# A change to a kernel

A Trainium2 kernel in raw Bass. Each change is traced through the code before it is run; then its result is given, and at the end why.

## The inputs

The reference program's inputs, by name, type and shape:

~~~text
x: float32 [1250, 512]
src: int32 [21250]
dst: int32 [21250]
L0_gnn_eps: float32 []
L0_gnn_W1: float32 [512, 1024]
L0_gnn_b1: float32 [1024]
L0_gnn_g1: float32 [1024]
L0_gnn_be1: float32 [1024]
L0_gnn_W2: float32 [1024, 512]
L0_gnn_b2: float32 [512]
L0_gnn_g2: float32 [512]
L0_gnn_be2: float32 [512]
L1_gnn_W1: float32 [512, 256]
L1_gnn_b1: float32 [256]
L1_gnn_W2: float32 [256, 512]
L1_gnn_b2: float32 [512]
~~~

## The kernel

This version passes the check below. Parts that the changes do not touch are left out, as marked.

~~~python
from contextlib import ExitStack
import concourse.bass as bass
from concourse import mybir
from concourse.alu_op_type import AluOpType as ALU
F32 = mybir.dt.float32
F32R = mybir.dt.float32r
BF16 = mybir.dt.bfloat16
I32 = mybir.dt.int32
ACT = mybir.ActivationFunctionType
AX_X = mybir.AxisListType.X
P = 128
EPS = 1e-5
BANK = 512
def cdiv(a, b):
    return -(-a // b)
def gnn_kernel(nc, x, src, dst, eps, w1, b1, g1, be1, w2, b2, g2, be2, lw1, lb1, lw2, lb2, out, at_spill):
    N, D = x.shape
    (E,) = src.shape
    H = w1.shape[1]
    L = lw1.shape[1]
    NT = cdiv(N, P)
    rows = [min(P, N - P * k) for k in range(NT)]
    DT, HT, LT = D // P, H // P, L // P
    WIN = 10
    NW = N // WIN
    RUN = 2 * P
    WG = 5
    NG = NW // WG
    KEYS = NT * WIN
    GCOLS = WG * KEYS
    ER = NW
    EC = E // ER
    assert N % WIN == 0 and NW % WG == 0 and E % ER == 0 and GCOLS <= BANK and NW <= P
    CH = [(0, 250), (250, 750), (750, 1250)]
    CHG = [5, 15, 25]
    assert CH[-1][1] == N and all(g * WG * WIN == c[1] for g, c in zip(CHG, CH))
    BT = HT + DT
    BIG = 4096.0
    ctx = ExitStack()
    with ctx:
        def sem(name):
            return ctx.enter_context(nc.semaphore(name))
        base = cdiv(nc.sbuf_base, 64) * 64
        KB = 1024
        R_X, R_X2, R_AT = base, base + 20 * KB, base + 60 * KB
        R_H0 = R_AT + cdiv(NT * N * 4, 64) * 64
        R_W = R_H0 + 2 * DT * N * 4
        R_HOT = R_W + 32 * KB
        R_MISC = R_HOT + 2 * cdiv(N * 4, 64) * 64
        cursor = [R_MISC]
        def at(name, shape, dt, offset):
            return nc.alloc_sbuf_tensor_at(name, shape, dt, offset=offset)
        def misc(name, shape, dt):
            n = 4 if dt != BF16 else 2
            for s in shape[1:]:
                n *= s
            o = cursor[0]
            cursor[0] += cdiv(n, 32) * 32
            return at(name, shape, dt, o)
# ... lines 60 to 64 left out
        AT = at("AT", [P, NT, N], F32R, R_AT)
# ... lines 66 to 78 left out
        lw2l = at("lw2l", [P, LT, D], F32R, R_H0 + DT * N * 4 + 12 * KB)
        lw1h = at("lw1h", [P, DT, L], F32R, R_HOT)
        lw1l = at("lw1l", [P, DT, L], F32R, R_HOT + 4 * KB)
        ATr = [at("ATr0", [P, 8, N], F32, R_X2), at("ATr1", [P, NT - 8, N], F32, R_W + 20 * KB)]
        A = at("A", [P, NT, N], F32R, R_AT)
        uh = at("uh", [P, NT, L], F32R, R_W)
        ul = at("ul", [P, NT, L], F32R, R_W + 10 * KB)
        vh = at("vh", [P, LT, N], F32R, R_H0)
# ... lines 87 to 92 left out
        TMP = [R_W]
        def tmp(name, shape, dt):
            o = TMP[0]
            TMP[0] += cdiv(shape[1] * 4, 32) * 32
            return at(name, shape, dt, o)
# ... lines 98 to 103 left out
        after = tmp("after", [P, NW], F32)
# ... lines 105 to 122 left out
        ident = misc("ident", [P, P], F32)
# ... lines 124 to 138 left out
        lb1h = misc("lb1h", [1, L], F32R)
        lb1l = misc("lb1l", [1, L], F32R)
        b2_all = misc("b2_all", [P, D], F32)
        deg = misc("deg", [P, NT], F32)
        deg1 = misc("deg1", [P, NT], F32)
        stats = misc("stats", [P, 18], F32)
        mv = misc("mv", [P, 2], F32)
# ... lines 146 to 152 left out
        u32 = misc("u32", [P, 2, L], F32)
        xth = at("xth", [P, 2, D], F32R, R_H0 + DT * N * 4)
        xtl = at("xtl", [P, 2, D], F32R, R_H0 + DT * N * 4 + 4 * KB)
        assert cursor[0] <= nc.sbuf_usable_end, (cursor[0], nc.sbuf_usable_end)
        ps = ctx.enter_context(nc.psum_tensor("ps", [P, 8, BANK], F32))
        dst_in, prev_in, src_in, eps_in_s, par_in, lb1_in, b2_in = (
            sem(n) for n in ("dst_in", "prev_in", "src_in", "eps_in_s", "par_in", "lb1_in", "b2_in"))
        x_in, w1_in, w2_in, lw_in, x_again = (sem(n) for n in ("x_in", "w1_in", "w2_in", "lw_in", "x_again"))
        spilled, AT_in, stored = sem("spilled"), sem("AT_in"), sem("stored")
        prev_set, const, ident_set = sem("prev_set"), sem("const"), sem("ident_set")
        dve = sem("dve")
        pool = sem("pool")
# ... lines 165 to 169 left out
        hot, built, AT_set = sem("hot"), sem("built"), sem("AT_set")
        gen_hot, gen_used, gen_sum, gen_copied = (
            sem(n) for n in ("gen_hot", "gen_used", "gen_sum", "gen_copied"))
        h0_sum, h0h_set, h0l_set = sem("h0_sum"), sem("h0h_set"), sem("h0l_set")
        z_sum, var_set, std_set, aff_set, act_set = (
            sem(n) for n in ("z_sum", "var_set", "std_set", "aff_set", "act_set"))
        a1h_set, a1l_set, a1l_last, w2h_set, w2l_set, deg_set = (
            sem(n) for n in ("a1h_set", "a1l_set", "a1l_last", "w2h_set", "w2l_set", "deg_set"))
        lwh_set, lwl_set = sem("lwh_set"), sem("lwl_set")
        h2_T, ln_var, ln_std_s, ln_aff, x1_set, x1_T, xth_set, xtl_set = (
            sem(n) for n in ("h2_T", "ln_var", "ln_std_s", "ln_aff", "x1_set", "x1_T", "xth_set", "xtl_set"))
        u_sum, u32_set, uh_set, ul_set, loops_set, A_T, A_set = (
            sem(n) for n in ("u_sum", "u32_set", "uh_set", "ul_set", "loops_set", "A_T", "A_set"))
        v_sum, vh_set, vl_set, base_set = sem("v_sum"), sem("vh_set"), sem("vl_set"), sem("base_set")
        y_sum, r2_set, ln2_var, ln2_std, ln2_aff, out_set = (
            sem(n) for n in ("y_sum", "r2_set", "ln2_var", "ln2_std", "ln2_aff", "out_set"))
        full = P * (N // P)
        def zbank(t, n):
            return 2 + 3 * (t % 2) + n
        def a1(part, kt):
            return part[kt // (HT // 2)][:, kt % (HT // 2), :]
        def atr(k):
            return ATr[0][:, k, :] if k < 8 else ATr[1][:, k - 8, :]
        NI = len(CH) * DT
        units = [(c * DT + d, k) for c in range(len(CH)) for d in range(DT) for k in range(NT)]
        per = DT * NT
# ... lines 196 to 204 left out
        def _(sp):
            sp.dma_start(dst_i[0:ER, :], dst.rearrange("(p f) -> p f", p=ER)).then_inc(dst_in, 16)
            sp.wait_ge(prev_set, 1)
            with nc.allow_non_contiguous_dma("one column of the edge rows"):
                sp.dma_start(prev_i[1:ER, :], dst.rearrange("(p f) -> p f", p=ER)[0:ER - 1, EC - 1:EC]
                             ).then_inc(prev_in, 16)
            half = NT // 2
            sp.dma_start(xs[:, 0:half, :], x[0:half * P, :].rearrange("(t p) d -> p t d", p=P)).then_inc(x_in, 16)
            sp.dma_start(xs[:, half:NT - 1, :], x[half * P:full, :].rearrange("(t p) d -> p t d", p=P)
                         ).then_inc(x_in, 16)
            sp.dma_start(xs[0:rows[-1], NT - 1, :], x[full:N, :]).then_inc(x_in, 16)
            sp.dma_start(src_i[0:ER, :], src.rearrange("(p f) -> p f", p=ER)).then_inc(src_in, 16)
            sp.dma_start(b2_all[:, :], lb2.rearrange("(o d) -> o d", o=1).broadcast_to([P, D])).then_inc(b2_in, 16)
            sp.dma_start(lb1r[:, :], lb1.rearrange("(o d) -> o d", o=1)).then_inc(lb1_in, 16)
            sp.wait_ge(xh_set, NT)
            sp.wait_ge(xl_set, NT)
            sp.dma_start(w1s[:, :, :], w1.rearrange("(k p) n -> p k n", p=P)).then_inc(w1_in, 16)
            sp.wait_ge(w1h_set, 1)
            sp.wait_ge(w1l_set, DT)
            sp.dma_start(w2s[:, :, :], w2.rearrange("(k p) n -> p k n", p=P)).then_inc(w2_in, 16)
            sp.wait_ge(AT_set, NG)
            sp.dma_start(at_spill, AT[:, :, :].bitcast(F32).rearrange("p k n -> p (k n)")).then_inc(spilled, 16)
            sp.wait_ge(z_sum, HT)
            sp.dma_start(lws[:, :, :], lw1.rearrange("(k p) n -> p k n", p=P)).then_inc(lw_in, 16)
            sp.dma_start(lw2s[:, :, :], lw2.rearrange("(k p) n -> p k n", p=P)).then_inc(lw_in, 16)
            sp.wait_ge(w2h_set, HT)
            sp.wait_ge(w2l_set, HT)
            sp.dma_start(xs[:, 0:NT - 1, :], x[0:full, :].rearrange("(t p) d -> p t d", p=P)).then_inc(x_again, 16)
            sp.dma_start(xs[0:rows[-1], NT - 1, :], x[full:N, :]).then_inc(x_again, 16)
            sp.wait_ge(z_sum, BT)
            sp.wait_ge(spilled, 16)
            sp.dma_start(ATr[0][:, :, :], at_spill[:, 0:8 * N].rearrange("p (k n) -> p k n", n=N)).then_inc(AT_in, 16)
            sp.dma_start(ATr[1][:, :, :], at_spill[:, 8 * N:NT * N].rearrange("p (k n) -> p k n", n=N)
                         ).then_inc(AT_in, 16)
            for k in range(NT):
                sp.wait_ge(out_set, k + 1)
                sp.dma_start(out[P * k:P * k + rows[k], :], xs[0:rows[k], k, :]).then_inc(stored, 16)
            sp.wait_ge(stored, 16 * NT)
            sp.wait_ge(src_in, 16)
        @block.gpsimd
        def _(pl):
            n = [0]
            def link(ins):
                n[0] += 1
                ins.then_inc(pool, 1)
                pl.wait_ge(pool, n[0])
# ... lines 251 to 270 left out
            nc.gpsimd.indirect_dma_start(run_s[0:NW, :], None, src.rearrange("(e o) -> e o", o=1),
                                         bass.IndirectOffsetOnAxis(ap=start_i[0:NW, :], axis=0)).then_inc(run_s_in, 16)
            for k in range(NT):
                pl.wait_ge(xh_set, k + 1)
                nc.gpsimd.tensor_tensor(xl[0:rows[k], k, :], xs[0:rows[k], k, :],
                                        xh[0:rows[k], k, :].bitcast(F32), ALU.subtract).then_inc(xl_set, 1)
            pl.wait_ge(w1h_set, 1)
            for d in range(DT):
                nc.gpsimd.tensor_tensor(wl[:, :, d * P:d * P + P], w1s[:, d, :].rearrange("p (m c) -> p m c", c=P),
                                        wh[:, :, d * P:d * P + P].bitcast(F32), ALU.subtract).then_inc(w1l_set, 1)
            for t in range(HT):
                pl.wait_ge(w2h_set, t + 1)
                nc.gpsimd.tensor_tensor(wl[:, t, :], w2s[:, t, :], wh[:, t, :].bitcast(F32),
                                        ALU.subtract).then_inc(w2l_set, 1)
                if t < HT - 1:
                    pl.wait_ge(a1h_set, t + 1)
                    nc.gpsimd.tensor_tensor(a1(a1l, t), a32[t % 2][:, :], a1(a1h, t).bitcast(F32),
                                            ALU.subtract).then_inc(a1l_set, 1)
            pl.wait_ge(lwh_set, 3)
            nc.gpsimd.tensor_tensor(lw1l[:, :, :], lws[:, :, :], lw1h[:, :, :].bitcast(F32),
                                    ALU.subtract).then_inc(lwl_set, 1)
            nc.gpsimd.tensor_tensor(lw2l[:, :, :], lw2s[:, :, :], lw2h[:, :, :].bitcast(F32),
                                    ALU.subtract).then_inc(lwl_set, 1)
            nc.gpsimd.tensor_tensor(lb1l[:, :], lb1r[:, :], lb1h[:, :].bitcast(F32),
                                    ALU.subtract).then_inc(lwl_set, 1)
            def loops(k):
                s = atr(k)[0:rows[k], P * k:P * k + rows[k]]
                nc.gpsimd.tensor_tensor(s, s, ident[0:rows[k], 0:rows[k]], ALU.add).then_inc(loops_set, 1)
            def u_low(k):
                pl.wait_ge(uh_set, k + 1)
                nc.gpsimd.tensor_tensor(ul[0:rows[k], k, :], u32[0:rows[k], k % 2, :],
                                        uh[0:rows[k], k, :].bitcast(F32), ALU.subtract).then_inc(ul_set, 1)
            for k in range(NT):
                u_low(k)
                if k == 3:
                    pl.wait_ge(AT_in, 32)
                    for j in range(NT):
                        loops(j)
        @block.scalar
        def _(act):
            for r, (v, t) in enumerate(((b1, HT), (g1, HT), (be1, HT), (b2, DT), (g2, DT), (be2, DT))):
                r0 = r * HT if r < 3 else 3 * HT + (r - 3) * DT
                act.dma_start(par_r[r0:r0 + t, :], v.rearrange("(t p) -> t p", p=P)).then_inc(par_in, 16)
            act.dma_start(eps_in[:, :], eps.rearrange("(o d) -> o d", o=1).broadcast_to([P, 1])).then_inc(eps_in_s, 16)
            for k in range(NT):
                if k == 0 or k == NT // 2 or k == NT - 1:
                    act.wait_ge(x_in, 48)
                nc.scalar.activation(xh[0:rows[k], k, :], xs[0:rows[k], k, :], ACT.Copy).then_inc(xh_set, 1)
            def group_out(g):
                act.wait_ge(built, g + 1)
                nc.scalar.activation(
                    AT[:, :, g * WG * WIN:(g + 1) * WG * WIN].rearrange("p k (w d) -> p k w d", w=WG),
                    ps[:, g % 2, 0:GCOLS].rearrange("p (w k d) -> p k w d", w=WG, k=NT), ACT.Copy
                ).then_inc(AT_set, 1)
            def h0_high(i):
                c, d = divmod(i, DT)
                c0, c1 = CH[c]
                act.wait_ge(h0_sum, i + 1)
                nc.scalar.activation(h0h[:, d, c0:c1], ps[:, 2 + i % 6, 0:c1 - c0], ACT.Copy).then_inc(h0h_set, 1)
# ... lines 330 to 351 left out
            def affine(t):
                act.wait_ge(var_set, t + 1)
                nc.scalar.activation(std[:, :], mv[:, 1:2], ACT.Sqrt, bias=epsc[:, :]).then_inc(std_set, 1)
                act.wait_ge(aff_set, t + 1)
                o = a32[t % 2][:, :] if t < HT else h2[:, t - HT, :]
                if t < HT and t >= 2:
                    act.wait_ge(a1l_set, t - 1)
                if t == HT:
                    act.wait_ge(z_sum, HT)
                z0 = zbank(t, 0)
                n0 = CH[0][1]
                nc.scalar.activation(o[:, 0:n0], ps[:, z0, 0:n0], ACT.Relu, bias=col[:, 3:4],
                                     scale=col[:, 2:3]).then_inc(act_set, 1)
                nc.scalar.activation(o[:, n0:N].rearrange("p (b c) -> p b c", b=2),
                                     ps[:, z0 + 1:z0 + 3, 0:(N - n0) // 2], ACT.Relu, bias=col[:, 3:4],
                                     scale=col[:, 2:3]).then_inc(act_set, 1)
            def w2_high(t):
                act.wait_ge(z_sum, t + 1)
                if t == 0:
                    act.wait_ge(w2_in, 16)
                nc.scalar.activation(wh[:, t, :], w2s[:, t, :], ACT.Copy).then_inc(w2h_set, 1)
            for t in range(HT):
                affine(t)
                if t == 0:
                    act.wait_ge(h0_sum, NI)
                if t == HT // 2:
                    act.wait_ge(spilled, 16)
                    act.wait_ge(deg_set, 1)
                act.wait_ge(act_set, 2 * t + 2)
                nc.scalar.activation(a1(a1h, t), a32[t % 2][:, :], ACT.Copy).then_inc(a1h_set, 1)
                w2_high(t)
            act.wait_ge(lw_in, 32)
            act.wait_ge(lb1_in, 16)
            act.wait_ge(a1l_set, HT - 1)
            act.wait_ge(a1l_last, 1)
            nc.scalar.activation(lw1h[:, :, :], lws[:, :, :], ACT.Copy).then_inc(lwh_set, 1)
            nc.scalar.activation(lw2h[:, :, :], lw2s[:, :, :], ACT.Copy).then_inc(lwh_set, 1)
            nc.scalar.activation(lb1h[:, :], lb1r[:, :], ACT.Copy).then_inc(lwh_set, 1)
            for t in range(HT, BT):
                affine(t)
            def ln_root(k):
                act.wait_ge(ln_var, k + 1)
                r = rows[k]
                nc.scalar.activation(ln_std[0:r, k % 2:k % 2 + 1], ln_mv[0:r, k % 2, 1:2], ACT.Sqrt,
                                     bias=epsc[0:r, :]).then_inc(ln_std_s, 1)
            def ln_apply(k):
                act.wait_ge(ln_aff, k + 1)
                r = rows[k]
                nc.scalar.activation(xs[0:r, k, :], xs[0:r, k, :], ACT.Identity, bias=ln_r[0:r, k % 2, 1:2],
                                     scale=ln_r[0:r, k % 2, 0:1]).then_inc(x1_set, 1)
            def xt_high(k):
                r = rows[k]
                act.wait_ge(x1_T, k + 1)
                if k == 0:
                    act.wait_ge(lwl_set, 3)
                if k >= 2:
                    act.wait_ge(u_sum, k - 1)
                nc.scalar.activation(xth[:, k % 2, :].rearrange("p (d c) -> p d c", c=P)[:, :, 0:r],
                                     ps[:, 2 + k % 2, :].rearrange("p (d c) -> p d c", c=P)[:, :, 0:r],
                                     ACT.Copy).then_inc(xth_set, 1)
            def u_relu(k):
                r = rows[k]
                act.wait_ge(u_sum, k + 1)
                if k >= 2:
                    act.wait_ge(ul_set, k - 1)
                nc.scalar.activation(u32[0:r, k % 2, :], ps[0:r, 4 + k % 2, 0:L], ACT.Relu).then_inc(u32_set, 1)
                act.wait_ge(u32_set, k + 1)
                nc.scalar.activation(uh[0:r, k, :], u32[0:r, k % 2, :], ACT.Copy).then_inc(uh_set, 1)
            def A_out(j):
                kd, q = divmod(j, 3)
                act.wait_ge(A_T, j + 1)
                c0, c1 = q * BANK, min(N, (q + 1) * BANK)
                nc.scalar.activation(A[0:rows[kd], kd, c0:c1], ps[0:rows[kd], 6 + j % 2, 0:c1 - c0],
                                     ACT.Copy).then_inc(A_set, 1)
            for s in range(NT + 3):
                if 0 <= s - 1 < NT:
                    ln_apply(s - 1)
# ... lines 429 to 431 left out
                    xt_high(s - 2)
                if 0 <= s - 3 < NT:
                    u_relu(s - 3)
                if s >= 7:
                    for j in range(5 * (s - 7), 5 * (s - 6)):
                        A_out(j)
            for i in range(LT * len(CH)):
                m, c = divmod(i, len(CH))
                c0, c1 = CH[c]
                act.wait_ge(v_sum, i + 1)
                nc.scalar.activation(vh[:, m, c0:c1], ps[:, i, 0:c1 - c0], ACT.Copy).then_inc(vh_set, 1)
            def ln2_root(k):
                act.wait_ge(ln2_var, k + 1)
                r = rows[k]
                nc.scalar.activation(ln_std[0:r, k % 2:k % 2 + 1], ln_mv[0:r, k % 2, 1:2], ACT.Sqrt,
                                     bias=epsc[0:r, :]).then_inc(ln2_std, 1)
            def ln2_apply(k):
                act.wait_ge(ln2_aff, k + 1)
                r = rows[k]
                nc.scalar.activation(xs[0:r, k, :], xs[0:r, k, :], ACT.Identity, bias=ln_r[0:r, k % 2, 1:2],
                                     scale=ln_r[0:r, k % 2, 0:1]).then_inc(out_set, 1)
# ... lines 453 to 458 left out
        def _(v):
            n = [0]
            def link(ins):
                n[0] += 1
                ins.then_inc(dve, 1)
                v.wait_ge(dve, n[0])
# ... lines 465 to 509 left out
            def one_hots(g):
                if g >= 2:
                    v.wait_ge(built, g - 1)
                w = slice(g * WG, (g + 1) * WG)
                nc.vector.tensor_tensor(
                    hot_s[g % 2][:, :, :, :], iota2[:, None, :, :].broadcast_to([P, WG, P, 2]),
                    loT[:, w, None, :].broadcast_to([P, WG, P, 2]), ALU.is_equal).then_inc(hot, 1)
                nc.vector.tensor_tensor(
                    hot_k[g % 2][:, :, :, :], iota2[:, None, 0:KEYS, :].broadcast_to([P, WG, KEYS, 2]),
                    keyT[:, w, None, :].broadcast_to([P, WG, KEYS, 2]), ALU.is_equal).then_inc(hot, 1)
            def h0_low(i):
                c, d = divmod(i, DT)
                c0, c1 = CH[c]
                v.wait_ge(h0h_set, i + 1)
                nc.vector.tensor_tensor(h0l[:, d, c0:c1], ps[:, 2 + i % 6, 0:c1 - c0],
                                        h0h[:, d, c0:c1].bitcast(F32), ALU.subtract).then_inc(h0l_set, 1)
# ... lines 526 to 560 left out
            def batch_norm(t):
                v.wait_ge(z_sum, t + 1)
                if t == 0:
                    v.wait_ge(par_set, 1)
                i = t if t < HT else t + 2 * HT
                step = HT if t < HT else DT
                b, g, be = (par[:, i + j * step:i + j * step + 1] for j in range(3))
                for c, (c0, c1) in enumerate(CH):
                    link(nc.vector.bn_stats(stats[:, 6 * c:6 * c + 6], ps[:, zbank(t, c), 0:c1 - c0]))
                nc.vector.bn_aggr(mv[:, :], stats[:, :]).then_inc(var_set, 1)
                v.wait_ge(var_set, t + 1)
                link(nc.vector.tensor_tensor(col[:, 0:1], mv[:, 0:1], b, ALU.add))
                link(nc.vector.tensor_tensor(col[:, 1:2], b, col[:, 0:1], ALU.subtract))
                v.wait_ge(std_set, t + 1)
                link(nc.vector.reciprocal(rstd[:, :], std[:, :]))
                if t >= 1:
                    v.wait_ge(act_set, 2 * t)
                link(nc.vector.tensor_tensor(col[:, 2:3], rstd[:, :], g, ALU.mult))
                nc.vector.scalar_tensor_tensor(out=col[:, 3:4], in0=col[:, 1:2], scalar=col[:, 2:3], in1=be,
                                               op0=ALU.mult, op1=ALU.add).then_inc(aff_set, 1)
            degs = [0, 3, 6, 8, 10]
            for t in range(HT):
                batch_norm(t)
                if t < len(degs) - 1:
                    a, b = degs[t], degs[t + 1]
                    link(nc.vector.tensor_reduce(deg[:, a:b], AT[:, a:b, :].bitcast(F32), AX_X, ALU.add))
                    if t == len(degs) - 2:
                        nc.vector.tensor_scalar(deg1[:, :], deg[:, :], 1.0, None, ALU.add).then_inc(deg_set, 1)
            v.wait_ge(a1h_set, HT)
            nc.vector.tensor_tensor(a1(a1l, HT - 1), a32[(HT - 1) % 2][:, :], a1(a1h, HT - 1).bitcast(F32),
                                    ALU.subtract).then_inc(a1l_last, 1)
            for t in range(HT, BT):
                batch_norm(t)
            def ln_stats(k):
                r = rows[k]
                v.wait_ge(h2_T, k + 1)
                link(nc.vector.scalar_tensor_tensor(out=xs[0:r, k, :], in0=xs[0:r, k, :], scalar=2.0,
                                                    in1=ps[0:r, k % 2, :], op0=ALU.mult, op1=ALU.add))
                link(nc.vector.bn_stats(ln_s[0:r, k % 2, :], xs[0:r, k, :]))
                nc.vector.bn_aggr(ln_mv[0:r, k % 2, :], ln_s[0:r, k % 2, :]).then_inc(ln_var, 1)
            def ln_scale(k, root, done):
                r = rows[k]
                v.wait_ge(root, k + 1)
                link(nc.vector.reciprocal(ln_r[0:r, k % 2, 0:1], ln_std[0:r, k % 2:k % 2 + 1]))
                nc.vector.scalar_tensor_tensor(out=ln_r[0:r, k % 2, 1:2], in0=ln_mv[0:r, k % 2, 0:1], scalar=-1.0,
                                               in1=ln_r[0:r, k % 2, 0:1], op0=ALU.mult, op1=ALU.mult).then_inc(done, 1)
            def xt_low(k):
                r = rows[k]
                v.wait_ge(xth_set, k + 1)
                nc.vector.tensor_tensor(xtl[:, k % 2, :].rearrange("p (d c) -> p d c", c=P)[:, :, 0:r],
                                        ps[:, 2 + k % 2, :].rearrange("p (d c) -> p d c", c=P)[:, :, 0:r],
                                        xth[:, k % 2, :].rearrange("p (d c) -> p d c", c=P)[:, :, 0:r].bitcast(F32),
                                        ALU.subtract).then_inc(xtl_set, 1)
# ... lines 614 to 623 left out
            def base(k):
                r = rows[k]
                v.wait_ge(x1_T, k + 1)
                nc.vector.scalar_tensor_tensor(out=xs[0:r, k, :], in0=b2_all[0:r, :], scalar=deg1[0:r, k:k + 1],
                                               in1=xs[0:r, k, :], op0=ALU.mult, op1=ALU.add).then_inc(base_set, 1)
            v.wait_ge(b2_in, 16)
            v.wait_ge(deg_set, 1)
            for i in range(LT * len(CH)):
                for k in range(2 * i, min(NT, 2 * i + 2)):
                    base(k)
# ... lines 634 to 638 left out
            def ln2_stats(k):
                r = rows[k]
                v.wait_ge(y_sum, k + 1)
                v.wait_ge(base_set, k + 1)
                nc.vector.tensor_tensor(xs[0:r, k, :], ps[0:r, (6 + k) % 8, :], xs[0:r, k, :], ALU.add).then_inc(r2_set, 1)
                v.wait_ge(r2_set, k + 1)
                link(nc.vector.bn_stats(ln_s[0:r, k % 2, :], xs[0:r, k, :]))
                nc.vector.bn_aggr(ln_mv[0:r, k % 2, :], ln_s[0:r, k % 2, :]).then_inc(ln2_var, 1)
# ... lines 647 to 654 left out
        def _(pe):
# ... lines 656 to 670 left out
            def build(g):
                pe.wait_ge(hot, 2 * g + 2)
                if g >= 2:
                    pe.wait_ge(AT_set, g - 1)
                for w in range(WG):
                    for c in range(2):
                        last = mm(ps[:, g % 2, w * KEYS:(w + 1) * KEYS], hot_s[g % 2][:, w, :, c],
                                  hot_k[g % 2][:, w, :, c], start=(c == 0), stop=(c == 1))
                last.then_inc(built, 1)
            def aggregate(i, k):
                c, d = divmod(i, DT)
                c0, c1 = CH[c]
                r = rows[k]
                o = ps[:, 2 + i % 6, 0:c1 - c0]
                if k == 0:
                    pe.wait_ge(AT_set, CHG[c])
                    if i == 0:
                        pe.wait_ge(diag_set, 1)
                    if i >= 6:
                        pe.wait_ge(h0l_set, i - 5)
                if i == 0:
                    pe.wait_ge(xl_set, k + 1)
                ds = slice(d * P, d * P + P)
                a, b = max(c0, P * k), min(c1, P * k + r)
                parts = [(xh, AT[0:r, k, c0:c1], o), (xl, AT[0:r, k, c0:c1], o)]
                if a < b:
                    dc = slice(a - P * k, b - P * k)
                    oo = ps[:, 2 + i % 6, a - c0:b - c0]
                    parts += [(xh, diag_h[0:r, dc], oo), (xl, diag_h[0:r, dc], oo), (xh, diag_l[0:r, dc], oo)]
                for j, (part, rhs, oo) in enumerate(parts):
                    last = mm(oo, part[0:r, k, ds], rhs, start=(k == 0 and j == 0),
                              stop=(k == NT - 1 and j == len(parts) - 1), skip_group_check=True)
                if k == NT - 1:
                    last.then_inc(h0_sum, 1)
# ... lines 705 to 711 left out
            with pe.Else():
                with pe.Fori(0, NT) as h:
# ... lines 714 to 724 left out
                    for c, (c0, c1) in enumerate(CH):
                        last = mm(ps[:, 2 + c, 0:c1 - c0], gen_0[0:ER, 0:P], gen_0[0:ER, 0:c1 - c0], start=False,
                                  stop=True, skip_group_check=True)
                    last.then_inc(gen_sum, 1)
                for u in units[0:(len(CH) - 1) * per]:
                    aggregate(*u)
            for u in tail_units:
                aggregate(*u)
            pe.wait_ge(w1l_set, DT)
            for t in range(HT):
                if t >= 2:
                    pe.wait_ge(act_set, 2 * t - 2)
                for c, (c0, c1) in enumerate(CH):
                    if t == 0:
                        pe.wait_ge(h0l_set, max(DT * (c + 1), 7 + c))
                    for d in range(DT):
                        for j, (w, h) in enumerate(((wh, h0h), (wl, h0h), (wh, h0l))):
                            last = mm(ps[:, zbank(t, c), 0:c1 - c0], w[:, t, d * P:d * P + P], h[:, d, c0:c1],
                                      start=(d == 0 and j == 0), stop=(d == DT - 1 and j == 2))
                last.then_inc(z_sum, 1)
            for t in range(HT, BT):
                m = t - HT
                pe.wait_ge(act_set, 2 * t - 2)
                for k in range(HT):
                    if t == HT:
                        pe.wait_ge(w2l_set, k + 1)
                        if k < HT - 1:
# ... lines 752 to 756 left out
                            last = mm(ps[:, zbank(t, c), 0:c1 - c0], w[:, k, m * P:m * P + P],
                                      a1(a, k)[:, c0:c1], start=(k == 0 and j == 0),
                                      stop=(k == HT - 1 and j == 2))
                last.then_inc(z_sum, 1)
            def h2_rows(k):
                r = rows[k]
                if k == 0:
                    pe.wait_ge(act_set, 2 * BT)
                if k >= 2:
                    pe.wait_ge(ln_var, k - 1)
                for m in range(DT):
                    last = nc.tensor.transpose(ps[0:r, k % 2, m * P:m * P + P], h2[:, m, P * k:P * k + r], ident[:, :])
                last.then_inc(h2_T, 1)
            def x1_cols(k):
                r = rows[k]
                pe.wait_ge(x1_set, k + 1)
                if k >= 2:
                    pe.wait_ge(xtl_set, k - 1)
                for d in range(DT):
                    last = nc.tensor.transpose(ps[:, 2 + k % 2, d * P:d * P + r], xs[0:r, k, d * P:d * P + P],
                                               ident[0:r, 0:r])
                last.then_inc(x1_T, 1)
            def hidden(k):
                r = rows[k]
                pe.wait_ge(xtl_set, k + 1)
                if k == 0:
                    pe.wait_ge(lwl_set, 3)
                if k >= 2:
                    pe.wait_ge(u32_set, k - 1)
                o = ps[0:r, 4 + k % 2, 0:L]
                mm(o, one_r[:, 0:r], lb1h[:, :], start=True, stop=False)
                mm(o, one_r[:, 0:r], lb1l[:, :], start=False, stop=False)
                for d in range(DT):
                    for j, (xt, w) in enumerate(((xth, lw1h), (xtl, lw1h), (xth, lw1l))):
                        last = mm(o, xt[:, k % 2, d * P:d * P + r], w[:, d, :], start=False,
                                  stop=(d == DT - 1 and j == 2))
                last.then_inc(u_sum, 1)
            def A_rows(j):
                kd, q = divmod(j, 3)
                if j == 0:
                    pe.wait_ge(loops_set, NT)
                if j >= 2:
                    pe.wait_ge(A_set, j - 1)
                for hi in range(4 * q, min(NT, 4 * q + 4)):
                    o = (hi - 4 * q) * P
                    last = nc.tensor.transpose(ps[0:rows[kd], 6 + j % 2, o:o + rows[hi]],
                                               atr(hi)[0:rows[hi], P * kd:P * kd + rows[kd]],
                                               ident[0:rows[hi], 0:rows[hi]])
                last.then_inc(A_T, 1)
            for s in range(NT + 3):
                if s < NT:
                    h2_rows(s)
                if 0 <= s - 2 < NT:
                    x1_cols(s - 2)
                if 0 <= s - 3 < NT:
                    hidden(s - 3)
                if s >= 7:
                    for j in range(5 * (s - 7), 5 * (s - 6)):
                        A_rows(j)
            for m in range(LT):
                for c, (c0, c1) in enumerate(CH):
                    i = m * len(CH) + c
                    for k in range(NT):
                        r = rows[k]
                        if i == 0:
                            pe.wait_ge(ul_set, k + 1)
                            pe.wait_ge(A_set, 3 * k + 3)
                        for j, part in enumerate((uh, ul)):
                            last = mm(ps[:, i, 0:c1 - c0], part[0:r, k, m * P:m * P + P], A[0:r, k, c0:c1],
                                      start=(k == 0 and j == 0), stop=(k == NT - 1 and j == 1))
                    last.then_inc(v_sum, 1)
            for k in range(NT):
                r = rows[k]
                ch = next(c for c, (c0, c1) in enumerate(CH) if P * k + r <= c1)
                pe.wait_ge(vl_set, (LT - 1) * len(CH) + ch + 1)
                b = (6 + k) % 8
                if k >= 2:
# ... lines 834 to 841 left out
_INS = ["x", "src", "dst", "L0_gnn_eps", "L0_gnn_W1", "L0_gnn_b1", "L0_gnn_g1", "L0_gnn_be1", "L0_gnn_W2",
        "L0_gnn_b2", "L0_gnn_g2", "L0_gnn_be2", "L1_gnn_W1", "L1_gnn_b1", "L1_gnn_W2", "L1_gnn_b2"]
def kernel(**inputs):
# ... lines 845 to 848 left out
    arrays, args = {}, []
    for name in _INS:
        a = np.ascontiguousarray(inputs[name]).reshape(np.shape(inputs[name]) or (1,))
        arrays[f"in_{name}"] = a
        args.append(nc.dram_tensor(f"in_{name}", a.shape, mybir.dt.from_np(a.dtype), kind="ExternalInput").ap())
    n, d = inputs["x"].shape
    args.append(nc.dram_tensor("out_0", (n, d), F32, kind="ExternalOutput").ap())
    args.append(nc.dram_tensor("at_spill", (P, cdiv(n, P) * n), F32, kind="Internal").ap())
    gnn_kernel(nc, *args)
    r = run_bass_kernel_spmd(nc, [arrays], core_ids=[0])
    return r.results[0]["out_0"]
~~~

## The check

Each version is built for the chip and then run in the instruction-level simulator with its race detector on. The run must end, and the outputs must be finite and agree with the reference within bounds. A version can fail by a data race, a semaphore race, a deadlock, NaN or inf, wrong values, a read of memory that it has not written, or a refusal by the build. The simulator fills memory that was never written with NaN and refuses most reads of bytes that still belong to an earlier tile. The race detector takes semaphore waits and drains, with what follows from them, as order. Queue order serves between TensorE's matmuls and transposes, except in the row-tile case below; on another engine it does not order a compute instruction's write after an earlier compute instruction's read, whatever the distance. It also counts as data races, when nothing orders them, two engines on one PSUM bank and 32-partition quadrant, reads included; two matmuls from different row tiles of one tiling mode into one bank and quadrant; and two Pool instructions in which different Q7 cores both read or both write the same 16 partitions, the cores being counted from each operand's start partition. A wait on an engine's compute instruction covers its earlier compute instructions. Most reads of SBUF or PSUM bytes last written under another tensor's name are refused, padding included.

## Change 1, to the kernel above

~~~diff
--- before.py
+++ after.py
@@ -13,7 +13,7 @@
 BANK = 512
 def cdiv(a, b):
     return -(-a // b)
-def gnn_kernel(nc, x, src, dst, eps, w1, b1, g1, be1, w2, b2, g2, be2, lw1, lb1, lw2, lb2, out, at_spill):
+def gnn_kernel(nc, x, src, dst, eps, w1, b1, g1, be1, w2, b2, g2, be2, lw1, lb1, lw2, lb2, out, a_spill):
     N, D = x.shape
     (E,) = src.shape
     H = w1.shape[1]
@@ -79,8 +79,7 @@
         lw2l = at("lw2l", [P, LT, D], F32R, R_H0 + DT * N * 4 + 12 * KB)
         lw1h = at("lw1h", [P, DT, L], F32R, R_HOT)
         lw1l = at("lw1l", [P, DT, L], F32R, R_HOT + 4 * KB)
-        ATr = [at("ATr0", [P, 8, N], F32, R_X2), at("ATr1", [P, NT - 8, N], F32, R_W + 20 * KB)]
-        A = at("A", [P, NT, N], F32R, R_AT)
+        A = [at("A0", [P, 8, N], F32R, R_X2), at("A1", [P, NT - 8, N], F32R, R_AT)]
         uh = at("uh", [P, NT, L], F32R, R_W)
         ul = at("ul", [P, NT, L], F32R, R_W + 10 * KB)
         vh = at("vh", [P, LT, N], F32R, R_H0)
@@ -139,7 +138,6 @@
         lb1h = misc("lb1h", [1, L], F32R)
         lb1l = misc("lb1l", [1, L], F32R)
         b2_all = misc("b2_all", [P, D], F32)
-        deg = misc("deg", [P, NT], F32)
         deg1 = misc("deg1", [P, NT], F32)
         stats = misc("stats", [P, 18], F32)
         mv = misc("mv", [P, 2], F32)
@@ -153,12 +151,16 @@
         u32 = misc("u32", [P, 2, L], F32)
         xth = at("xth", [P, 2, D], F32R, R_H0 + DT * N * 4)
         xtl = at("xtl", [P, 2, D], F32R, R_H0 + DT * N * 4 + 4 * KB)
+        stage = [at(f"stage{i}", [P, BANK], F32R, R_X + (16 + 2 * i) * KB) for i in range(2)]
+        stage += [misc(f"stage{i}", [P, BANK], F32R) for i in range(2, 5)]
         assert cursor[0] <= nc.sbuf_usable_end, (cursor[0], nc.sbuf_usable_end)
         ps = ctx.enter_context(nc.psum_tensor("ps", [P, 8, BANK], F32))
         dst_in, prev_in, src_in, eps_in_s, par_in, lb1_in, b2_in = (
             sem(n) for n in ("dst_in", "prev_in", "src_in", "eps_in_s", "par_in", "lb1_in", "b2_in"))
         x_in, w1_in, w2_in, lw_in, x_again = (sem(n) for n in ("x_in", "w1_in", "w2_in", "lw_in", "x_again"))
-        spilled, AT_in, stored = sem("spilled"), sem("AT_in"), sem("stored")
+        stored = sem("stored")
+        spilled = [sem(f"spilled{i}") for i in range(len(stage))]
+        A_in = [sem(f"A_in{i}") for i in range(cdiv(NT, 2))]
         prev_set, const, ident_set = sem("prev_set"), sem("const"), sem("ident_set")
         dve = sem("dve")
         pool = sem("pool")
@@ -178,8 +180,9 @@
         lwh_set, lwl_set = sem("lwh_set"), sem("lwl_set")
         h2_T, ln_var, ln_std_s, ln_aff, x1_set, x1_T, xth_set, xtl_set = (
             sem(n) for n in ("h2_T", "ln_var", "ln_std_s", "ln_aff", "x1_set", "x1_T", "xth_set", "xtl_set"))
-        u_sum, u32_set, uh_set, ul_set, loops_set, A_T, A_set = (
-            sem(n) for n in ("u_sum", "u32_set", "uh_set", "ul_set", "loops_set", "A_T", "A_set"))
+        u_sum, u32_set, uh_set, ul_set = (sem(n) for n in ("u_sum", "u32_set", "uh_set", "ul_set"))
+        loops_set, A_T, A_act, A_dve, a1_first_used = (
+            sem(n) for n in ("loops_set", "A_T", "A_act", "A_dve", "a1_first_used"))
         v_sum, vh_set, vl_set, base_set = sem("v_sum"), sem("vh_set"), sem("vl_set"), sem("base_set")
         y_sum, r2_set, ln2_var, ln2_std, ln2_aff, out_set = (
             sem(n) for n in ("y_sum", "r2_set", "ln2_var", "ln2_std", "ln2_aff", "out_set"))
@@ -188,8 +191,19 @@
             return 2 + 3 * (t % 2) + n
         def a1(part, kt):
             return part[kt // (HT // 2)][:, kt % (HT // 2), :]
-        def atr(k):
-            return ATr[0][:, k, :] if k < 8 else ATr[1][:, k - 8, :]
+        def a_rows(k):
+            return A[0][:, k, :] if k < 8 else A[1][:, k - 8, :]
+        AQ = cdiv(N, BANK)
+        NJ = NT * AQ
+        JT = 6
+        assert NJ % JT == 0 and NJ // JT <= HT // 2 + 1 and NJ % len(stage) == 0
+        def part_cols(j):
+            q = j % AQ
+            return q * BANK, min(N, (q + 1) * BANK)
+        def part_out(j):
+            c0, c1 = part_cols(j)
+            r = rows[j // AQ]
+            return stage[j % len(stage)][0:r, 0:c1 - c0], ps[0:r, j % 2, 0:c1 - c0]
         NI = len(CH) * DT
         units = [(c * DT + d, k) for c in range(len(CH)) for d in range(DT) for k in range(NT)]
         per = DT * NT
@@ -222,8 +236,12 @@
             sp.wait_ge(w1h_set, 1)
             sp.wait_ge(w1l_set, DT)
             sp.dma_start(w2s[:, :, :], w2.rearrange("(k p) n -> p k n", p=P)).then_inc(w2_in, 16)
-            sp.wait_ge(AT_set, NG)
-            sp.dma_start(at_spill, AT[:, :, :].bitcast(F32).rearrange("p k n -> p (k n)")).then_inc(spilled, 16)
+            for j in range(NJ):
+                sp.wait_ge((A_act, A_dve)[j % 2], j // 2 + 1)
+                kd = j // AQ
+                c0, c1 = part_cols(j)
+                sp.dma_start(a_spill[P * kd:P * kd + rows[kd], c0:c1], part_out(j)[0]
+                             ).then_inc(spilled[j % len(stage)], 16)
             sp.wait_ge(z_sum, HT)
             sp.dma_start(lws[:, :, :], lw1.rearrange("(k p) n -> p k n", p=P)).then_inc(lw_in, 16)
             sp.dma_start(lw2s[:, :, :], lw2.rearrange("(k p) n -> p k n", p=P)).then_inc(lw_in, 16)
@@ -231,11 +249,18 @@
             sp.wait_ge(w2l_set, HT)
             sp.dma_start(xs[:, 0:NT - 1, :], x[0:full, :].rearrange("(t p) d -> p t d", p=P)).then_inc(x_again, 16)
             sp.dma_start(xs[0:rows[-1], NT - 1, :], x[full:N, :]).then_inc(x_again, 16)
-            sp.wait_ge(z_sum, BT)
-            sp.wait_ge(spilled, 16)
-            sp.dma_start(ATr[0][:, :, :], at_spill[:, 0:8 * N].rearrange("p (k n) -> p k n", n=N)).then_inc(AT_in, 16)
-            sp.dma_start(ATr[1][:, :, :], at_spill[:, 8 * N:NT * N].rearrange("p (k n) -> p k n", n=N)
-                         ).then_inc(AT_in, 16)
+            for i in range(len(stage)):
+                sp.wait_ge(spilled[i], 16 * (NJ // len(stage)))
+            sp.wait_ge(a1_first_used, 1)
+            for i, k in enumerate(range(0, NT, 2)):
+                if k == 8:
+                    sp.wait_ge(z_sum, BT)
+                if rows[k + 1] == P:
+                    sp.dma_start(A[0][:, k:k + 2, :], a_spill[P * k:P * k + 2 * P, :].rearrange(
+                        "(t p) n -> p t n", p=P)).then_inc(A_in[i], 16)
+                else:
+                    sp.dma_start(a_rows(k), a_spill[P * k:P * k + P, :]).then_inc(A_in[i], 16)
+                    sp.dma_start(a_rows(k + 1)[0:rows[k + 1], :], a_spill[P * k + P:N, :]).then_inc(A_in[i], 16)
             for k in range(NT):
                 sp.wait_ge(out_set, k + 1)
                 sp.dma_start(out[P * k:P * k + rows[k], :], xs[0:rows[k], k, :]).then_inc(stored, 16)
@@ -278,6 +303,11 @@
             for d in range(DT):
                 nc.gpsimd.tensor_tensor(wl[:, :, d * P:d * P + P], w1s[:, d, :].rearrange("p (m c) -> p m c", c=P),
                                         wh[:, :, d * P:d * P + P].bitcast(F32), ALU.subtract).then_inc(w1l_set, 1)
+            pl.wait_ge(h0_sum, NI)
+            for k in range(NT):
+                own = AT[0:rows[k], k, P * k:P * k + rows[k]]
+                nc.gpsimd.tensor_tensor(own, own.bitcast(F32), ident[0:rows[k], 0:rows[k]], ALU.add
+                                        ).then_inc(loops_set, 1)
             for t in range(HT):
                 pl.wait_ge(w2h_set, t + 1)
                 nc.gpsimd.tensor_tensor(wl[:, t, :], w2s[:, t, :], wh[:, t, :].bitcast(F32),
@@ -293,19 +323,12 @@
                                     ALU.subtract).then_inc(lwl_set, 1)
             nc.gpsimd.tensor_tensor(lb1l[:, :], lb1r[:, :], lb1h[:, :].bitcast(F32),
                                     ALU.subtract).then_inc(lwl_set, 1)
-            def loops(k):
-                s = atr(k)[0:rows[k], P * k:P * k + rows[k]]
-                nc.gpsimd.tensor_tensor(s, s, ident[0:rows[k], 0:rows[k]], ALU.add).then_inc(loops_set, 1)
             def u_low(k):
                 pl.wait_ge(uh_set, k + 1)
                 nc.gpsimd.tensor_tensor(ul[0:rows[k], k, :], u32[0:rows[k], k % 2, :],
                                         uh[0:rows[k], k, :].bitcast(F32), ALU.subtract).then_inc(ul_set, 1)
             for k in range(NT):
                 u_low(k)
-                if k == 3:
-                    pl.wait_ge(AT_in, 32)
-                    for j in range(NT):
-                        loops(j)
         @block.scalar
         def _(act):
             for r, (v, t) in enumerate(((b1, HT), (g1, HT), (be1, HT), (b2, DT), (g2, DT), (be2, DT))):
@@ -370,16 +393,31 @@
                 if t == 0:
                     act.wait_ge(w2_in, 16)
                 nc.scalar.activation(wh[:, t, :], w2s[:, t, :], ACT.Copy).then_inc(w2h_set, 1)
+            def A_out(j):
+                act.wait_ge(A_T, j + 1)
+                if j >= len(stage):
+                    act.wait_ge(spilled[j % len(stage)], 16 * (j // len(stage)))
+                o, i = part_out(j)
+                nc.scalar.activation(o, i, ACT.Copy).then_inc(A_act, 1)
+            for j in range(0, JT, 2):
+                A_out(j)
             for t in range(HT):
                 affine(t)
+                more = list(range((t + 1) * JT, min(NJ, (t + 2) * JT), 2))
+                if more:
+                    A_out(more[0])
                 if t == 0:
                     act.wait_ge(h0_sum, NI)
                 if t == HT // 2:
-                    act.wait_ge(spilled, 16)
-                    act.wait_ge(deg_set, 1)
+                    act.wait_ge(A_T, NJ)
+                    act.wait_ge(deg_set, NT)
                 act.wait_ge(act_set, 2 * t + 2)
                 nc.scalar.activation(a1(a1h, t), a32[t % 2][:, :], ACT.Copy).then_inc(a1h_set, 1)
+                for j in more[1:2]:
+                    A_out(j)
                 w2_high(t)
+                for j in more[2:]:
+                    A_out(j)
             act.wait_ge(lw_in, 32)
             act.wait_ge(lb1_in, 16)
             act.wait_ge(a1l_set, HT - 1)
@@ -417,12 +455,6 @@
                 nc.scalar.activation(u32[0:r, k % 2, :], ps[0:r, 4 + k % 2, 0:L], ACT.Relu).then_inc(u32_set, 1)
                 act.wait_ge(u32_set, k + 1)
                 nc.scalar.activation(uh[0:r, k, :], u32[0:r, k % 2, :], ACT.Copy).then_inc(uh_set, 1)
-            def A_out(j):
-                kd, q = divmod(j, 3)
-                act.wait_ge(A_T, j + 1)
-                c0, c1 = q * BANK, min(N, (q + 1) * BANK)
-                nc.scalar.activation(A[0:rows[kd], kd, c0:c1], ps[0:rows[kd], 6 + j % 2, 0:c1 - c0],
-                                     ACT.Copy).then_inc(A_set, 1)
             for s in range(NT + 3):
                 if 0 <= s - 1 < NT:
                     ln_apply(s - 1)
@@ -432,9 +464,6 @@
                     xt_high(s - 2)
                 if 0 <= s - 3 < NT:
                     u_relu(s - 3)
-                if s >= 7:
-                    for j in range(5 * (s - 7), 5 * (s - 6)):
-                        A_out(j)
             for i in range(LT * len(CH)):
                 m, c = divmod(i, len(CH))
                 c0, c1 = CH[c]
@@ -578,14 +607,25 @@
                 link(nc.vector.tensor_tensor(col[:, 2:3], rstd[:, :], g, ALU.mult))
                 nc.vector.scalar_tensor_tensor(out=col[:, 3:4], in0=col[:, 1:2], scalar=col[:, 2:3], in1=be,
                                                op0=ALU.mult, op1=ALU.add).then_inc(aff_set, 1)
-            degs = [0, 3, 6, 8, 10]
+            def A_out(j):
+                v.wait_ge(A_T, j + 1)
+                if j >= len(stage):
+                    v.wait_ge(spilled[j % len(stage)], 16 * (j // len(stage)))
+                o, i = part_out(j)
+                nc.vector.tensor_copy(o, i).then_inc(A_dve, 1)
+            v.wait_ge(loops_set, NT)
+            for j in range(1, JT, 2):
+                A_out(j)
             for t in range(HT):
                 batch_norm(t)
-                if t < len(degs) - 1:
-                    a, b = degs[t], degs[t + 1]
-                    link(nc.vector.tensor_reduce(deg[:, a:b], AT[:, a:b, :].bitcast(F32), AX_X, ALU.add))
-                    if t == len(degs) - 2:
-                        nc.vector.tensor_scalar(deg1[:, :], deg[:, :], 1.0, None, ALU.add).then_inc(deg_set, 1)
+                more = list(range((t + 1) * JT + 1, min(NJ, (t + 2) * JT), 2))
+                for i in range(3):
+                    for j in more[i:i + 1]:
+                        A_out(j)
+                    k = 3 * t + i
+                    if k < NT:
+                        nc.vector.tensor_reduce(deg1[:, k:k + 1], AT[:, k, :].bitcast(F32), AX_X,
+                                                ALU.add).then_inc(deg_set, 1)
             v.wait_ge(a1h_set, HT)
             nc.vector.tensor_tensor(a1(a1l, HT - 1), a32[(HT - 1) % 2][:, :], a1(a1h, HT - 1).bitcast(F32),
                                     ALU.subtract).then_inc(a1l_last, 1)
@@ -627,7 +667,7 @@
                 nc.vector.scalar_tensor_tensor(out=xs[0:r, k, :], in0=b2_all[0:r, :], scalar=deg1[0:r, k:k + 1],
                                                in1=xs[0:r, k, :], op0=ALU.mult, op1=ALU.add).then_inc(base_set, 1)
             v.wait_ge(b2_in, 16)
-            v.wait_ge(deg_set, 1)
+            v.wait_ge(deg_set, NT)
             for i in range(LT * len(CH)):
                 for k in range(2 * i, min(NT, 2 * i + 2)):
                     base(k)
@@ -730,6 +770,17 @@
                     aggregate(*u)
             for u in tail_units:
                 aggregate(*u)
+            def A_rows(j):
+                kd, q = divmod(j, AQ)
+                pe.wait_ge(loops_set, kd + 1)
+                if j >= 2:
+                    pe.wait_ge((A_act, A_dve)[j % 2], j // 2)
+                for ks in range(4 * q, min(NT, 4 * q + 4)):
+                    o = (ks - 4 * q) * P
+                    last = nc.tensor.transpose(ps[0:rows[kd], j % 2, o:o + rows[ks]],
+                                               AT[0:rows[ks], ks, P * kd:P * kd + rows[kd]].bitcast(F32),
+                                               ident[0:rows[ks], 0:rows[ks]])
+                last.then_inc(A_T, 1)
             pe.wait_ge(w1l_set, DT)
             for t in range(HT):
                 if t >= 2:
@@ -741,11 +792,18 @@
                         for j, (w, h) in enumerate(((wh, h0h), (wl, h0h), (wh, h0l))):
                             last = mm(ps[:, zbank(t, c), 0:c1 - c0], w[:, t, d * P:d * P + P], h[:, d, c0:c1],
                                       start=(d == 0 and j == 0), stop=(d == DT - 1 and j == 2))
-                last.then_inc(z_sum, 1)
-            for t in range(HT, BT):
+                    if c == len(CH) - 1:
+                        last.then_inc(z_sum, 1)
+                    for j in range(t * JT + 2 * c, min(NJ, t * JT + 2 * c + 2)):
+                        A_rows(j)
+            half = HT // 2
+            runs = [(t, 0, HT) for t in range(HT, BT - 2)]
+            runs += [(t, k0, k0 + half) for k0 in (0, half) for t in (BT - 2, BT - 1)]
+            for t, k0, k1 in runs:
                 m = t - HT
-                pe.wait_ge(act_set, 2 * t - 2)
-                for k in range(HT):
+                if k0 == 0:
+                    pe.wait_ge(act_set, 2 * t - 2)
+                for k in range(k0, k1):
                     if t == HT:
                         pe.wait_ge(w2l_set, k + 1)
                         if k < HT - 1:
@@ -757,7 +815,10 @@
                             last = mm(ps[:, zbank(t, c), 0:c1 - c0], w[:, k, m * P:m * P + P],
                                       a1(a, k)[:, c0:c1], start=(k == 0 and j == 0),
                                       stop=(k == HT - 1 and j == 2))
-                last.then_inc(z_sum, 1)
+                if k1 == HT:
+                    last.then_inc(z_sum, 1)
+                elif t == BT - 1:
+                    last.then_inc(a1_first_used, 1)
             def h2_rows(k):
                 r = rows[k]
                 if k == 0:
@@ -791,18 +852,6 @@
                         last = mm(o, xt[:, k % 2, d * P:d * P + r], w[:, d, :], start=False,
                                   stop=(d == DT - 1 and j == 2))
                 last.then_inc(u_sum, 1)
-            def A_rows(j):
-                kd, q = divmod(j, 3)
-                if j == 0:
-                    pe.wait_ge(loops_set, NT)
-                if j >= 2:
-                    pe.wait_ge(A_set, j - 1)
-                for hi in range(4 * q, min(NT, 4 * q + 4)):
-                    o = (hi - 4 * q) * P
-                    last = nc.tensor.transpose(ps[0:rows[kd], 6 + j % 2, o:o + rows[hi]],
-                                               atr(hi)[0:rows[hi], P * kd:P * kd + rows[kd]],
-                                               ident[0:rows[hi], 0:rows[hi]])
-                last.then_inc(A_T, 1)
             for s in range(NT + 3):
                 if s < NT:
                     h2_rows(s)
@@ -810,9 +859,6 @@
                     x1_cols(s - 2)
                 if 0 <= s - 3 < NT:
                     hidden(s - 3)
-                if s >= 7:
-                    for j in range(5 * (s - 7), 5 * (s - 6)):
-                        A_rows(j)
             for m in range(LT):
                 for c, (c0, c1) in enumerate(CH):
                     i = m * len(CH) + c
@@ -820,9 +866,9 @@
                         r = rows[k]
                         if i == 0:
                             pe.wait_ge(ul_set, k + 1)
-                            pe.wait_ge(A_set, 3 * k + 3)
+                            pe.wait_ge(A_in[k // 2], 16 if rows[k - k % 2 + 1] == P else 32)
                         for j, part in enumerate((uh, ul)):
-                            last = mm(ps[:, i, 0:c1 - c0], part[0:r, k, m * P:m * P + P], A[0:r, k, c0:c1],
+                            last = mm(ps[:, i, 0:c1 - c0], part[0:r, k, m * P:m * P + P], a_rows(k)[0:r, c0:c1],
                                       start=(k == 0 and j == 0), stop=(k == NT - 1 and j == 1))
                     last.then_inc(v_sum, 1)
             for k in range(NT):
@@ -853,7 +899,7 @@
         args.append(nc.dram_tensor(f"in_{name}", a.shape, mybir.dt.from_np(a.dtype), kind="ExternalInput").ap())
     n, d = inputs["x"].shape
     args.append(nc.dram_tensor("out_0", (n, d), F32, kind="ExternalOutput").ap())
-    args.append(nc.dram_tensor("at_spill", (P, cdiv(n, P) * n), F32, kind="Internal").ap())
+    args.append(nc.dram_tensor("a_spill", (n, n), F32R, kind="Internal").ap())
     gnn_kernel(nc, *args)
     r = run_bass_kernel_spmd(nc, [arrays], core_ids=[0])
     return r.results[0]["out_0"]
~~~

### Trace

1. The diff in its order.
 - The DRAM scratch becomes `a_spill`, (n, n), F32R.
 - `ATr` and the old `A` go. `A0` [P,8,N] sits at `R_X2` and `A1` [P,2,N] at `R_AT`.
 - `deg` goes. Five `stage` tiles come: 0 and 1 at `R_X` + 16 KB and + 18 KB, 2 to 4 in misc.
 - Semaphores: `spilled[0..4]`, `A_in[0..4]`, `A_act`, `A_dve` and `a1_first_used`.
 - SP: 30 spill DMAs, and paired reloads after `a1_first_used`.
 - Pool: diagonal adds into `AT` after `h0_sum`.
 - ACT and DVE: `A_out` on even and odd j, from PSUM banks 0 and 1. DVE reduces `deg1` per k.
 - PE: `A_rows` inside the z loop, and the last two output tiles split into halves.
 - The v matmuls read `a_rows(k)` and wait on `A_in`.

2. Sizes. CH ends at 1250, so N = 1250, NT = 10 and rows[9] = 98. `xtl` lies 4 KB after `xth` [P,2,D], which fits D = 512 and DT = 4. `ul` lies 10 KB after `uh` [P,10,L], so L = 256 and LT = 2. `R_W` has 32 KB for wh and wl of HT·2 KB each, so HT = 8 and BT = 12. AQ = 3, NJ = 30, JT = 6. The assertions hold: 30 % 6 = 0, 5 <= 5, 30 % 5 = 0.

3. Could the z loop deadlock?
 - First trip: PE issues A_rows(0..5) in pairs after each chunk. A_rows(2) waits `A_act` >= 1, which ACT's A_out(0) gives after `A_T` >= 1. ACT's 0, 2, 4 and DVE's 1, 3, 5 all stand before affine(0) and batch_norm(0), and PE needs neither of those yet.
 - Middle trip, t = 2: PE waits `act_set` >= 2, from affine(0). ACT then meets j = 12, 14, 16 in its t = 1 trip, and these need PE's t = 2. affine(1) precedes them and needs nothing of PE's t = 2.
 - Last trip, t = 4: A_rows(28) waits `A_act` >= 14, met by j = 26 in ACT's t = 3 trip, which comes before w2_high(3). A_rows(29) waits `A_dve` >= 14, met by j = 27. ACT's `A_T` >= 30 at t = 4 comes after all its own A_outs.
 - `deg_set` reaches 10 in DVE's t = 3 trip, after j = 25, 27, 29. SP serves each spill in j order and needs no later z_sum first.
 No cycle appears.

4. Do banks 0 and 1 collide? zbank uses 2 to 7. Earlier group_out reads of banks 0 and 1 are covered by `AT_set` >= 25, awaited in `aggregate`. A_rows(j) on bank j % 2 waits for A_out(j-2), which is the same engine and bank. h2_rows later waits `act_set` >= 24, which lies behind every A_out on ACT, and behind DVE's through `aff_set`. This closes.

5. Are the diagonal adds ordered? Pool waits `h0_sum` >= 12 before writing `AT`, so PE's aggregate reads are over. Transposes wait `loops_set` >= kd + 1. For kd = 0 they read columns 0..127 of every ks. Pool's later adds touch columns P·k of slice k, and slice ks = 1 columns 0..127 are not among them, so the overlap is only at ks = kd. DVE waits `loops_set` >= 10 before reducing. The added 1 replaces the old `tensor_scalar` +1. This closes.

6. Does a1's second half overwrite `AT` too soon? At t = 4 ACT waits `A_T` >= 30 and `deg_set` >= 10. Those are all transposes and all reductions. Pool's a1l follows `a1h_set`. This closes.

7. Is the reload of A safe? The first halves of a1 fit `R_X2` (4·1250·4 = 20000 bytes per part, 40000 for A0). Their placement lines are left out, but the old `spilled` wait at HT // 2 points that way. Runs are (8), (9), (10, 0-4), (11, 0-4), (10, 4-8), (11, 4-8). `a1_first_used` fires after (11, 0-4), and tiles 10 and 11 hold disjoint banks 2-4 and 5-7, so their open groups coexist. A1 waits z_sum >= 12. SP waits all five `spilled[i]` >= 96 before the first reload. `A_in[4]` takes two DMAs and is awaited at 32; the others at 16. This closes.

8. Who uses `R_X` + 16 KB to + 20 KB? `w1s` and `w2s` are 16 KB each and end before it. The region from `R_X` to `R_X2` is 20 KB, exactly xs [P,10,512] F32. The `xs` line itself is left out, but the printed offsets leave this place: 18 KB for slices 0-8 and 2 KB for slice 9. So stage0 is xs slice 8 and stage1 is xs slice 9.
 Start of use: the first A_out follows `loops_set` or `A_T`, behind `h0_sum`, and PE took `xl_set` up to 10. The old xs readers are therefore done.

9. End of use. stage0 carries j = 0, 5, 10, 15, 20, 25, and stage1 carries 1, 6, 11, 16, 21, 26. Who waits for the DMAs of j = 25 and j = 26? The wait in A_out is `spilled[j % 5]` >= 16·(j // 5). For j = 25 that is `spilled[0]` >= 80, which proves only j = 20. There is no j = 30. The only wait for 96 is in SP's `for i in range(len(stage))` loop.
 SP's order is: 30 spills, `z_sum` >= 8, lws and lw2s loads, `w2h_set` >= 8, `w2l_set` >= 8, then `sp.dma_start(xs[:, 0:NT - 1, :], ...)` and `sp.dma_start(xs[0:rows[-1], NT - 1, :], ...)`, and only then the `spilled` loop. The x_again loads write bytes 0..18 KB and 18..20 KB of `R_X`, over both stages.

10. Does another chain order it? `z_sum` 8 comes from PE, whose A_rows waits reach `A_act` and `A_dve`. Those are the copies that fill the stage, not the DMAs that drain it. `w2h_set` 8 comes from ACT, whose last stage waits are `spilled[j % 5]` >= 80 at most. `w2l_set` comes from Pool, which waits no `spilled`. DVE likewise stops at 80. So the reads of j = 25 (stage0) and j = 26 (stage1) have no completion wait ahead of the overwrite. The Trainium skill's DMA page says the dependent DMA must be issued after a wait on the first one's semaphore, and the same queue is not a substitute. In time the spill is probably long finished, about three z tiles earlier, but no wait orders it. The removed code had its spill source in `AT`, so this x_again load had nothing to wait for there.

11. Remaining places. The spill DMA writes [r, c1-c0] from the same stage extent that A_out wrote, and a_spill is fully covered (3 column parts, 98 rows last). Tensor operands are legal: PSUM reads on ACT and DVE only, and transposes take an F32 view with F32 PSUM output. Misc grows by 6144 - 64 bytes. Fixed regions sum to 61440 + 50048 + 40000 + 32768 + 10112 = 194368 bytes, leaving about 18.6 KB less base for misc. The printed misc tiles with the new stages take about 13 KB; the rest is left out, so the total cannot be formed.

12. Weighing. The certain finding is the x_again load over stage0 and stage1 against the unawaited spill reads of j = 25 and 26. No deadlock or earlier value fault was found. A space refusal is possible but unsupported. The forecast is a data race.

Verdict before the run: it fails with a data race (chance of passing: 12 in 100).

### Result

The version was refused by the build.

~~~text
ValueError: only gpsimd can initiate dmas that cast (dtypes that differ, or float32r to float32r), but attempted to cast in_=AP(tensor=SBTensorHandle(name='stage0_144', shape=VecI64([128, 512]), dtype=dt.float32r, base_partition=0, manual_sbuf_range=(32896, 34944), manual_base_name='stage0', donated_from=None), offset=0, ap=[[512, 128], [1, 512]], const_val=None, runtime_checks=(), dep_tracking_offset=None) to out=AP(tensor=DRamTensorHandle(name='a_spill', shape=VecI64([1250, 1250]), dtype=dt.float32r, base_partition=0, manual_sbuf_range=None, manual_base_name=None, donated_from=None), offset=0, ap=[[1250, 128], [1, 512]], const_val=None, runtime_checks=(), dep_tracking_offset=None)
  line 903, in kernel: gnn_kernel(nc, *args)
  line 218, in gnn_kernel: @block.sync
  line 243, in _: sp.dma_start(a_spill[P * kd:P * kd + rows[kd], c0:c1], part_out(j)[0]
~~~

## Trying a fix

The message refuses an SP transfer from `stage0` to `a_spill`, both `float32r`: even equal `float32r` types count as a cast, and only gpsimd may issue one. Change 1 typed the scratch F32R and spills F32R stages from SP. A repair must spill an F32 view into F32 scratch. The same slip stands in SP's reloads, whose destinations A0 and A1 are F32R. Viewing these as F32 would leave F32R matmul operands written without an F32R output, so Pool issues them as F32-to-F32R casts, after its `lwl_set` work and the same waits. Step 9 found a second fault: the `x_again` loads overwrite stage0 and stage1 before `spilled` reaches 96. SP's five waits therefore move ahead of those loads, and Pool repeats them before reading the scratch.

~~~diff
--- before.py
+++ after.py
@@ -241,5 +241,5 @@
                 kd = j // AQ
                 c0, c1 = part_cols(j)
-                sp.dma_start(a_spill[P * kd:P * kd + rows[kd], c0:c1], part_out(j)[0]
+                sp.dma_start(a_spill[P * kd:P * kd + rows[kd], c0:c1], part_out(j)[0].bitcast(F32)
                              ).then_inc(spilled[j % len(stage)], 16)
             sp.wait_ge(z_sum, HT)
@@ -248,18 +248,8 @@
             sp.wait_ge(w2h_set, HT)
             sp.wait_ge(w2l_set, HT)
+            for i in range(len(stage)):
+                sp.wait_ge(spilled[i], 16 * (NJ // len(stage)))
             sp.dma_start(xs[:, 0:NT - 1, :], x[0:full, :].rearrange("(t p) d -> p t d", p=P)).then_inc(x_again, 16)
             sp.dma_start(xs[0:rows[-1], NT - 1, :], x[full:N, :]).then_inc(x_again, 16)
-            for i in range(len(stage)):
-                sp.wait_ge(spilled[i], 16 * (NJ // len(stage)))
-            sp.wait_ge(a1_first_used, 1)
-            for i, k in enumerate(range(0, NT, 2)):
-                if k == 8:
-                    sp.wait_ge(z_sum, BT)
-                if rows[k + 1] == P:
-                    sp.dma_start(A[0][:, k:k + 2, :], a_spill[P * k:P * k + 2 * P, :].rearrange(
-                        "(t p) n -> p t n", p=P)).then_inc(A_in[i], 16)
-                else:
-                    sp.dma_start(a_rows(k), a_spill[P * k:P * k + P, :]).then_inc(A_in[i], 16)
-                    sp.dma_start(a_rows(k + 1)[0:rows[k + 1], :], a_spill[P * k + P:N, :]).then_inc(A_in[i], 16)
             for k in range(NT):
                 sp.wait_ge(out_set, k + 1)
@@ -324,4 +314,16 @@
             nc.gpsimd.tensor_tensor(lb1l[:, :], lb1r[:, :], lb1h[:, :].bitcast(F32),
                                     ALU.subtract).then_inc(lwl_set, 1)
+            for i in range(len(stage)):
+                pl.wait_ge(spilled[i], 16 * (NJ // len(stage)))
+            pl.wait_ge(a1_first_used, 1)
+            for i, k in enumerate(range(0, NT, 2)):
+                if k == 8:
+                    pl.wait_ge(z_sum, BT)
+                if rows[k + 1] == P:
+                    pl.dma_start(A[0][:, k:k + 2, :], a_spill[P * k:P * k + 2 * P, :].rearrange(
+                        "(t p) n -> p t n", p=P)).then_inc(A_in[i], 16)
+                else:
+                    pl.dma_start(a_rows(k), a_spill[P * k:P * k + P, :]).then_inc(A_in[i], 16)
+                    pl.dma_start(a_rows(k + 1)[0:rows[k + 1], :], a_spill[P * k + P:N, :]).then_inc(A_in[i], 16)
             def u_low(k):
                 pl.wait_ge(uh_set, k + 1)
@@ -900,5 +902,5 @@
     n, d = inputs["x"].shape
     args.append(nc.dram_tensor("out_0", (n, d), F32, kind="ExternalOutput").ap())
-    args.append(nc.dram_tensor("a_spill", (n, n), F32R, kind="Internal").ap())
+    args.append(nc.dram_tensor("a_spill", (n, n), F32, kind="Internal").ap())
     gnn_kernel(nc, *args)
     r = run_bass_kernel_spmd(nc, [arrays], core_ids=[0])
~~~

Every SP spill is then F32 to F32, and every reload is a gpsimd cast into F32R. Counts stay 96 per `spilled`, 16 for four `A_in` and 32 for the last. Pool's wait for `z_sum` 12 follows its `lwl_set` work and precedes `u_low`, which needs later PE results, so no cycle appears. The remaining risks are the misc space, a limit on casting DMAs, and hidden placements of a1 and `wl`. A pass is more likely than not. Chance of passing: 66 in 100.

The patched version passed the check.

The run confirms that the build accepts the patched transfers and the detector finds no race; it was not run on a chip. The patch removes the fault that was reported, and its moved waits close the overwrite that the trace inferred. The try's "must" is too strong: by the message, gpsimd could also have issued the F32R spills. The patch gives up reloads on SP: they now wait behind Pool's `lwl_set` work. An F32 view on SP breaks no printed rule, so the move's need is unproven. By step 8's reading of `xs`, whose declaration is left out, only stage0 and stage1 lie under it, so SP's waits on `spilled[2]` to `spilled[4]` are more than needed.

## Why change 1 failed

The rule is in the Trainium skill's DMA page as well as in the refusal: a cast belongs on the gpsimd queue, and a float32r source is read as float32, so a float32r destination always casts.

Before the change, `AT[:, :, :].bitcast(F32)`, an F32 `at_spill` and the F32 `ATr` tiles kept both directions plain F32 copies on SP.

The moved `spilled` waits have no part in this message; they answer the overwrite of steps 9 and 10.

On a chip. The build refuses this version, so no program exists and nothing reaches a chip.

The trace in hindsight. Step 11 went wrong. It wrote "Tensor operands are legal" after looking at compute operands only, and checked the spill DMA for extent alone. Step 1 had recorded that `a_spill` became F32R, but no step tested its dtype against the SP queue. The declarations of `stage`, `A` and `a_spill`, with `sp.dma_start`, settle it, and so does the removed `.bitcast(F32)` on the old spill. Step 12 therefore ranked a data race first, though a build refusal precedes any race.

The unawaited overwrite of steps 9 and 10 follows from the printed waits together with the placement of `xs`, which is left out and which step 8 inferred. Within one ring a later write does come after an earlier read, but a DMA's packets may be spread over several engines, and nothing is ordered across those: the 98-row load over stage1 is split over the engines otherwise than the 128-partition spill of j = 26, so a shared byte can ride different engines in the two. No run showed the race, since the failing version was never built. The patched version lacks it: SP's waits for 96 now stand before both x_again loads.

Step 3 also misplaced one event: it put `deg_set` = 10 after j = 25, 27 and 29. In DVE's t = 3 trip the reduction of k = 9 stands at i = 0, after A_out(25) and before A_out(27) and A_out(29). The count is still reached in that trip, so no cycle follows. The sums in steps 2 and 11 and the semaphore thresholds in step 3 hold.

To carry over. When a change retypes a DMA's source, destination or DRAM scratch to float32r, or drops a `bitcast(F32)`, check each such DMA's source and destination dtypes against its issuing engine before tracing any order: on any queue but gpsimd's, dtypes that differ, or a float32r destination, are refused as a cast.
